# A change to a kernel

A Trainium2 kernel in raw Bass. Each change is traced through the code before it is run; then its result is given, and at the end why.

## The inputs

From the reference program:

~~~python
kernel_name = 'mk_conv_preact_d2_conv_nchw128_r2_3a5c0e'
~~~

The reference program's inputs, by name, type and shape:

~~~text
x: float32 [8, 64, 80, 80]
L0_conv_w_off: float32 [18, 64, 3, 3]
L0_conv_b_off: float32 [18]
L0_conv_w_conv: float32 [64, 64, 3, 3]
L0_conv_b_conv: float32 [64]
L1_conv_gamma: float32 [64]
L1_conv_beta: float32 [64]
L1_conv_w1: float32 [128, 64]
L1_conv_b1: float32 [128]
L1_conv_w2: float32 [64, 128]
L1_conv_b2: float32 [64]
~~~

## The kernel

This version passes the check below. Parts that the changes do not touch are left out, as marked.

~~~python
import itertools
from contextlib import ExitStack
import numpy as np
import concourse.bass as bass
from concourse import mybir
F32 = mybir.dt.float32
BF16 = mybir.dt.bfloat16
F16 = mybir.dt.float16
I32 = mybir.dt.int32
ALU = mybir.AluOpType
ACT = mybir.ActivationFunctionType
AX = mybir.AxisListType
N_IMG, C, H, W = 8, 64, 80, 80
PAIRS = N_IMG // 2
PX = H * W
P = 2 * C
TAPS = 9
GEN = 9
HID = 2 * C
WP = W + 2
HP = H + 2
BAND = 8
BANDS = H // BAND
LAST = PAIRS * BANDS
BPX = BAND * W
TILES = BPX // 128
NT = BANDS * TILES
ROWS = 4
CPX = ROWS * W
CHUNKS = H // ROWS
EPS = 1e-5
ENTRY = 2 * C
IMG_ENTRIES = W + PX
X0 = W + 1
SEG = 16
SPR = W // SEG
SLOTS = P // SEG
NSEG = H * SPR
AHEAD = 64
MAGIC = 12582912.0
STAT = 400
PIECES = 4
PIECE = PX // PIECES
PART = 4
LN_SHIFT = 2.0 ** 30
XBUFS = PAIRS
RING = 3
HALF_NT = NT // 2
ZRING = 3
_COLS = {}
_n = 0
for _name, _w in [("ident", P), ("group", P), ("selz", 12), ("grid", NT * 2), ("blk", 32), ("hash_hi", 32),
                  ("hash_lo", 32), ("tri", H), ("pair", H), ("iota", NSEG), ("place", 2 * SPR), ("one", 1),
                  ("order", SPR), ("lower", GEN * GEN)]:
    _COLS[_name] = (_n, _n + _w)
    _n += _w
N_CONST = _n
def constants():
    c = np.zeros((P, N_CONST), np.float32)
    def put(name, a):
        c[:a.shape[0], _COLS[name][0]:_COLS[name][1]] = a
    put("ident", np.eye(P))
    k = np.arange(P)
    put("group", 0.5 * (k[:, None] // 2 == k[None, :] // 2))
    sel = np.zeros((P, 3, 4))
    for j in range(4):
        for dy in range(3):
            for part in (0, C):
                sel[part + PART * (3 * j + dy):part + PART * (3 * j + dy) + 3, dy, j] = 1.0
    sel = sel.reshape(P, 12)
    put("selz", sel)
    line = np.linspace(-1.0, 1.0, H, dtype=np.float32)
    pixel = np.arange(NT)[None, :] * P + k[:, None]
    put("grid", np.stack([line[pixel // W], line[pixel % W]], -1).reshape(P, NT * 2))
    blk = np.zeros((P, 32))
    blk[k, k // C] = 1.0
    put("blk", blk)
    code = np.random.RandomState(7).randint(1, 1 << 16, C)
    for name, part in (("hash_hi", code // 256 * 256), ("hash_lo", code % 256)):
        m = np.zeros((P, 32))
        m[k, k // C] = np.tile(part, 2)
        put(name, m)
    h = np.arange(H)
    put("tri", (h[:, None] < h[None, :]) * 1.0)
    put("pair", (h[:, None] == h[None, :]) * 1.0 + (h[:, None] + 1 == h[None, :]))
    put("iota", np.tile(np.arange(NSEG), (P, 1)))
    first = h[:, None] * W + np.arange(SPR) * SEG
    put("place", np.concatenate([first, first % W], 1))
    put("one", np.ones((P, 1)))
    put("order", h[:, None] * SPR + np.arange(SPR))
    j = np.arange(GEN)
    put("lower", np.tile((j[None, :] < j[:, None]).reshape(1, -1) * 1.0, (P, 1)))
    return c
class Chain:
    def __init__(self, eng, sem):
        self.eng, self.sem, self.n = eng, sem, 0
    def link(self, ins):
        ins.then_inc(self.sem, 1)
        self.n += 1
        self.eng.wait_ge(self.sem, self.n)
A_LEAD, D_LAG = 12, 14
NORM_IN = A_LEAD + 1
NORM_X1 = BANDS + 2
STAT_SLOTS = (-17, -16, -15, -15)
MAPS = D_LAG + BANDS
FIRST_SLOT, END_SLOT = -NORM_IN - 1, BANDS * (PAIRS - 1) + MAPS + 5
SHIFTS = [3 + 3 * (b % ZRING == 0 and b > 0) + 3 * (b % ZRING == ZRING - 1) + (b == 0) + (b == BANDS - 1) for b in range(BANDS)]
ZFULL = 3000
def shifts_before(i, u):
    return sum(SHIFTS[k % BANDS] if k >= BANDS else 3 for k in range(i) if k % 2 == u)
def inside_all(i):
    return i if 0 <= i < LAST else None
def at_slot(s, offset):
    q, rest = divmod(s - offset, BANDS)
    return q if rest == 0 and 0 <= q < PAIRS else None
def program(nc, x_d, w_off_d, b_off_d, w_conv_d, b_conv_d, gamma_d, beta_d, w1_d, b1_d, w2_d, b2_d, const_d, tables, sums, kmap_d, out_d):
    with ExitStack() as ctx:
        def sb(name, shape, dt=F32):
            return ctx.enter_context(nc.sbuf_tensor(name, shape, dt))
        def sem(name):
            return ctx.enter_context(nc.semaphore(name))
        cst = sb("cst", [P, N_CONST])
        def const(name, rows=P):
            a, b = _COLS[name]
            return cst[0:rows, a:b]
        off_lhs = sb("off_lhs", [P, P])
        selz_h = sb("selz_h", [P, 12], F16)
        b_off_raw = sb("b_off_raw", [P, 2 * TAPS])
        conv_lhs = sb("conv_lhs", [P, 2, TAPS, C], F16)
        conv_scale = sb("conv_scale", [P, 4])
        ident_h = sb("ident_h", [P, P], F16)
        w1_dup = sb("w1_dup", [P, HID])
        w1_gain = sb("w1_gain", [P, 2, HID])
        w2_lhs = sb("w2_lhs", [HID, C])
        vec = sb("vec", [P, 8])
        b_conv, gamma, beta, b1, b2, b_both = (vec[:, k:k + 1] for k in range(6))
        grid_b = const("grid").rearrange("p (t o) -> p t o", o=2)
        hash_lhs = sb("hash_lhs", [P, 2, 32], BF16)
        blk_bf = sb("blk_bf", [P, 32], BF16)
        xb = [sb(f"xb{k}", [P, X0 + PX + 2 * W]) for k in range(XBUFS)]
        g_band = sb("g_band", [P, BPX])
        d_band = sb("d_band", [P, 2, BPX])
        m_band = sb("m_band", [96, BPX])
        e_band = sb("e_band", [P, 2, BPX])
        hid = sb("hid", [P, 2, 2, CPX])
        tok = sb("tok", [P, 2, TILES, 2, C])
        zband = sb("zband", [P, 2, BAND, WP], F16)
        zmoved = sb("zmoved", [P, (ZRING * BAND + 2) * W], F16)
        zeros_h = sb("zeros_h", [P, W], F16)
        zero_rows = sb("zero_rows", [W, C])
        gat = sb("gat", [P, 2, TILES, 2, 2 * ENTRY])
        idx_i = sb("idx_i", [P, NT, 2], I32)
        wgt = sb("wgt", [P, NT * 2, 4])
        wsplit = sb("wsplit", [P, TILES, 2, 2, C], F16)
        wring = sb("wring", [P, 2, RING * BAND + 2, WP], F16)
        xd = sb("xd", [P, 42, 42])
        up = sb("up", [P, BAND, 42])
        hsum = up[:].rearrange("p h w -> p (h w)")[:, 0:BAND * (W // 2)]
        s_band = sb("s_band", [P, BPX], BF16)
        q_band = sb("q_band", [P, BPX], BF16)
        raw = xb[PAIRS - 1]
        at = 0
        w_off_raw = raw[:, at:at + 2 * TAPS * TAPS]
        at += 2 * TAPS * TAPS
        conv_raw = raw[:, at:at + C * TAPS]
        at += C * TAPS
# ... lines 167 to 214 left out
        def windows(dy):
            return bass.AP(patch[:].tensor, patch[:, 0, dy, 0:1].offset,
                           [list(patch[:].ap[0]), [1, 3], [3 * (SEG + 2), SLOTS], [1, SEG]])
        def split_pixels(t):
            return t.rearrange("p j (s w) -> p j s w", s=SLOTS)
        def band_of(buf, b):
            return buf[:, X0 + b * BPX:X0 + (b + 1) * BPX]
        def chunk_of(buf, b, k):
            return buf[:, X0 + (2 * b + k) * CPX:X0 + (2 * b + k + 1) * CPX]
        ps = ctx.enter_context(nc.psum_tensor("ps", [P, 8, 512], F32))
        flat = ps[:, :, :].rearrange("p b n -> p (b n)")
        TURN, CONV, TWO, FFN, SMALL = 0, 2, 4, 6, 7
# ... lines 227 to 256 left out
        def pair_rows(q, u):
            return BANDS // 2 * (q + 1)
        @block.sync
        def _(sp):
            sp.dma_start(cst[:, :], const_d).then_inc(c_in, 16)
            def load_x(q):
                for k in range(PIECES):
                    sp.dma_start(xb[q % XBUFS][:, X0 + k * PIECE:X0 + (k + 1) * PIECE], x_d[q][:, k * PIECE:(k + 1) * PIECE])\
                      .then_inc(x_in[q % XBUFS][k], 16)
# ... lines 266 to 293 left out
            def shift_taps(i):
                b, u = i % BANDS, i % 2
                at = 1 + BAND * (b % ZRING)
                if i < BANDS:
                    sp.wait_ge(z_sb, AHEAD + i + 1)
                    for dx in range(3):
                        sp.dma_start(zfull[dx:P - 16:PART, (1 + b * BAND) * W:(1 + (b + 1) * BAND) * W].rearrange("p (h w) -> p h w", w=W),
                                     zband[dx:P - 16:PART, u, :, dx:dx + W]).then_inc(z_shift[u], 16)
                    return
                copies = [(at, 0, BAND)]
                if b % ZRING == 0 and b > 0:
                    copies.append((1 + BAND * ZRING, 0, 1))
                if b % ZRING == ZRING - 1:
                    copies.append((0, BAND - 1, 1))
                sp.wait_ge(z_sb, AHEAD + i + 1)
                sp.wait_ge(off_ps, AHEAD + (i if b == 0 else i - 1))
                for to, first, rows in copies:
                    for dx in range(3):
                        sp.dma_start(zmoved[dx:P - 16:PART, to * W:(to + rows) * W].rearrange("p (h w) -> p h w", w=W),
                                     zband[dx:P - 16:PART, u, first:first + rows, dx:dx + W]).then_inc(z_shift[u], 16)
                if b == 0:
                    sp.dma_start(zmoved[0:P - 16, 0:W], zeros_h[0:P - 16, :]).then_inc(z_shift[u], 16)
                if b == BANDS - 1:
                    sp.dma_start(zmoved[0:P - 16, (at + BAND) * W:(at + BAND + 1) * W], zeros_h[0:P - 16, :]).then_inc(z_shift[u], 16)
            def store_sums(i):
                q, b = divmod(i, BANDS)
                sp.wait_ge(m_sb, AHEAD + 2 * i + 2)
                if b == 0 and q:
                    sp.wait_ge(maps_in, 16 * 4 * q)
                for k in (2, 1, 0):
                    sp.dma_start(sums[k][:, b * BPX:(b + 1) * BPX], m_band[32 * k:32 * k + 2, :]).then_inc(m_out, 16)
            def store_y(i):
                q, b = divmod(i, BANDS)
                u = i % 2
                sp.wait_ge(y_ok, AHEAD + 2 * i + 2)
                sp.dma_start(out_d[q][:, b * BPX:(b + 1) * BPX], e_band[:, u]).then_inc(y_out[u], 16)
            def load_maps(q):
                sp.wait_ge(m_out, AHEAD + 16 * 3 * BANDS * (q + 1))
                for kind in range(3):
                    sp.dma_start(maps[:, kind], sums[kind].rearrange("i (h w) -> h i w", w=W)).then_inc(maps_in, 16)
                sp.dma_start(below[0:H - 1], sums[1][:, W:PX].rearrange("i (h w) -> h i w", w=W)).then_inc(maps_in, 16)
            def store_counts(q):
                sp.wait_ge(kmap_ok, q + 1)
                sp.dma_start(kmap_d.rearrange("(h w) i -> h (w i)", w=W), kmap_px[:].rearrange("p w i -> p (w i)")).then_inc(kmap_out, 16)
            def special(q):
                sp.wait_ge(lst_ok, q + 1)
                runs_here = sp.value_load(runs[0:1, 0:1], min_val=1, max_val=NSEG // SLOTS)
                before = sp.value_load(runs[0:1, 1:2], min_val=0, max_val=NSEG // SLOTS * PAIRS)
                sp.wait_ge(kmap_out, 16 * (q + 1))
                with sp.Fori(0, runs_here) as i:
                    for slot in range(SLOTS):
                        px = sp.value_load(lst[0:1, bass.ds(i * SLOTS + slot, 1)], min_val=0, max_val=PX - SEG)
                        if slot == 0:
                            sp.wait_ge(r_done, AHEAD + before + i)
                        sp.dma_start(counts_b[slot * SEG:(slot + 1) * SEG, :], kmap_d[bass.ds(px, SEG), :]).then_inc(counts_in, 16)
            for s in range(FIRST_SLOT, END_SLOT):
                a, m = inside_all(s + A_LEAD), inside_all(s - D_LAG)
                if s == -10:
                    load_x(1)
                if s == 0:
                    load_x(2)
                if s == BANDS // 2:
                    sp.wait_ge(ready, 3)
                    sp.wait_ge(off_ps, AHEAD + BANDS)
                    load_x(3)
                if at_slot(s, MAPS) is not None:
                    load_maps(at_slot(s, MAPS))
                if at_slot(s, MAPS + 3) is not None:
                    store_counts(at_slot(s, MAPS + 3))
                if a is not None and a % BANDS == 1 and a > BANDS:
                    shift_taps(a - 1)
                if a is not None:
                    store_tokens(a)
                if m is not None:
                    store_sums(m)
                    store_y(m)
                if a is not None and (a % BANDS > 0 or a == 0):
                    shift_taps(a)
                if at_slot(s, MAPS + 4) is not None:
                    special(at_slot(s, MAPS + 4))
        @block.gpsimd
        def _(pool):
            for counter in (d_ok, z_ps, t_ps, wtok_ok, z_sb, z_high, tok_ok, w_sb, w_ps, x1_ok, m_ps, m_sb, feat_ok, h_sb, f_ps, y_ok, e_ok,
                            r_done, conv_ps, off_ps, *tok_out, m_out, *z_shift, *y_out):
                pool.sem_inc(counter, AHEAD)
            nc.gpsimd.memset(zero_rows[:, :], 0.0).then_inc(pool_zero, 1)
            nc.gpsimd.memset(zeros_h[:, :], 0.0).then_inc(pool_zero, 1)
            nc.gpsimd.memset(zband[:], 0.0).then_inc(pool_zero, 1)
            nc.gpsimd.memset(zmoved[:, :], 0.0).then_inc(pool_zero, 1)
            nc.gpsimd.memset(zfull, 0.0).then_inc(pool_zero, 1)
            nc.gpsimd.memset(wring[:], 0.0).then_inc(pool_zero, 1)
            nc.gpsimd.memset(patch[:], 0.0).then_inc(pool_zero, 1)
            for k in range(PAIRS - 1):
                nc.gpsimd.memset(xb[k][:, 0:X0], 0.0).then_inc(pool_zero, 1)
                nc.gpsimd.memset(xb[k][:, X0 + PX:], 0.0).then_inc(pool_zero, 1)
            pool.wait_ge(table_zero, 16 * 4 * PAIRS)
            for n in range(LAST):
                q, b, u = n // BANDS, n % BANDS, n % 2
                if b == 0:
                    for k in range(2):
                        pool.wait_ge(tok_out[k], AHEAD + 16 * 4 * pair_rows(q, k))
                if b % 5 == 0:
                    pool.wait_ge(idx_ok, 2 * q + b // 5 + 1)
                pool.wait_ge(wtok_ok, AHEAD + n - 1)
                for t in range(TILES):
                    for im in range(2):
                        pool.indirect_dma_start(gat[:, u, t, im, :], None, tables[q][:, :],
                                                bass.IndirectOffsetOnAxis(ap=idx_i[:, b * TILES + t, im:im + 1], axis=0))\
                            .then_inc(gat_in[u], 16)
        @block.scalar
        def _(act):
            own = Chain(act, act_own)
            act.preload_act_table_set("natural_log_exp_and_others")
            act.wait_ge(c_in, 16)
            act.wait_ge(pool_zero, 3)
            def rsqrt_seed(src, mid, dst, given, taken, count):
                act.wait_ge(given, count)
                own.link(nc.scalar.activation(mid, src, ACT.Ln))
                nc.scalar.activation(dst, mid, ACT.Exp, scale=-0.5).then_inc(taken, 1)
# ... lines 413 to 437 left out
            def to_ring(n):
# ... lines 439 to 444 left out
                image = flat[:, TURN * 512:TURN * 512 + BPX].bitcast(F16).rearrange("p (i h w) -> p i h w", i=2, w=W)
                if n % RING == 0 and b > 0:
                    nc.scalar.activation(wring[:, :, 0, 1:1 + W], wring[:, :, RING * BAND, 1:1 + W], ACT.Copy)
                    nc.scalar.activation(wring[:, :, RING * BAND + 1, 1:1 + W], image[:, :, 0, :], ACT.Copy)
# ... lines 449 to 481 left out
            def special(q):
                x, sv = xb[q], svs[:, q % 2]
                act.wait_ge(lst_ok, q + 1)
                act.wait_ge(pool_zero, 7 + 2 * (PAIRS - 1))
                act.wait_ge(ready, 3)
                for u in range(2):
                    act.wait_ge(y_out[u], AHEAD + 16 * pair_rows(q, u))
                runs_here = act.value_load(runs[0:1, 0:1], min_val=1, max_val=NSEG // SLOTS)
                before = act.value_load(runs[0:1, 1:2], min_val=0, max_val=NSEG // SLOTS * PAIRS)
                with act.Fori(0, runs_here) as i:
                    batch = before + i
                    px = []
                    for slot in range(SLOTS):
                        px.append(act.value_load(lst[0:1, bass.ds(i * SLOTS + slot, 1)], min_val=0, max_val=PX - SEG))
                        if slot == 0:
                            act.wait_ge(r_done, AHEAD + before + i)
                        act.wait_ge(lst_ok, q + 1)
                        ins = nc.scalar.activation(patch[:, slot], x[:, bass.ds(px[slot] + X0 - W - 1, 3 * W)].rearrange(
                            "p (r w) -> p r w", w=W)[:, :, 0:SEG + 2], ACT.Identity, bias=sv[:, 8:9], scale=sv[:, 7:8])
                    ins.then_inc(r_act, 1)
                    act.wait_ge(r_dve, batch * 6 + 1)
                    for dy in range(3):
                        ins = nc.scalar.activation(split_pixels(gsq[:, 3 * dy:3 * dy + 3]), windows(dy), ACT.Square)
                    ins.then_inc(r_act, 1)
                    act.wait_ge(r_dve, batch * 6 + 3)
                    nc.scalar.activation(rn[:, 1], rn[:, 0], ACT.Ln, scale=LN_SHIFT).then_inc(ln_r, 1)
                    act.wait_ge(ln_r, batch + 1)
                    nc.scalar.activation(rn[:, 2], rn[:, 1], ACT.Exp, scale=-0.5).then_inc(r_act, 1)
                    act.wait_ge(r_dve, batch * 6 + 4)
                    nc.scalar.activation(sel[:, 0], sim[:, :, :], ACT.Exp).then_inc(r_act, 1)
                    act.wait_ge(r_pe, batch * 4 + 3)
                    for im in range(2):
                        ins = nc.scalar.activation(hid_sp[:, im, :], ps[:, im, 0:P], ACT.Relu, bias=b1)
                    ins.then_inc(r_act, 1)
                    act.wait_ge(r_done, AHEAD + batch + 1)
                    for slot in range(SLOTS):
                        act.dma_start(out_d[q][:, bass.ds(px[slot], SEG)], y_sp[:, slot * SEG:(slot + 1) * SEG]).then_inc(y_fix, 16)
            for s in range(FIRST_SLOT, END_SLOT):
                n, a, m = inside_all(s), inside_all(s + A_LEAD), inside_all(s - D_LAG)
                a1, m1 = inside_all(s + 1 + A_LEAD), inside_all(s + 1 - D_LAG)
                norm, norm_in = at_slot(s, NORM_X1), at_slot(s, -NORM_IN)
                if m is not None:
# ... lines 524 to 542 left out
                if norm is not None:
                    rsqrt_seed(sv[:, 11:12], sv[:, 5:6], sv[:, 12:13], ln_in, ln_out, 2 * norm + 2)
                if m1 is not None:
                    features(m1)
                    own_term(m1)
                if a1 is not None:
                    normalised(a1)
# ... lines 550 to 552 left out
        def _(v):
# ... lines 554 to 560 left out
            v.wait_ge(setup_dve, 4)
            def next_stats(q, first, end):
                for n in range(first, end):
                    v.wait_ge(x_in[q][(n * STAT) // PIECE], 16)
                    ins = nc.vector.bn_stats(stats_a[:, n * 6:(n + 1) * 6], xb[q][:, X0 + n * STAT:X0 + (n + 1) * STAT])
                if end == 16:
                    link(ins)
# ... lines 568 to 580 left out
            def input_norm_begin(q):
                link(nc.vector.bn_aggr(sa[:, 0:2], stats_a[:, :]))
                nc.vector.tensor_copy(sa[:, 18:20], sa[:, 0:2]).then_inc(grp_in_a, 1)
# ... lines 584 to 609 left out
            def late_setup():
                link(nc.vector.tensor_copy(ident_h[:, :], const("ident")))
                link(nc.vector.tensor_reduce(conv_scale[:, 0:1], conv_raw[:, :], AX.X, ALU.max))
                link(nc.vector.tensor_reduce(conv_scale[:, 1:2], conv_raw[:, :], AX.X, ALU.min))
                link(nc.vector.scalar_tensor_tensor(out=conv_scale[:, 0:1], in0=conv_scale[:, 1:2], scalar=-1.0, in1=conv_scale[:, 0:1],
                                                    op0=ALU.mult, op1=ALU.max))
                link(nc.vector.tensor_scalar(conv_scale[:, 2:3], conv_scale[:, 0:1], 1e-30, 1.0 / 256, ALU.max, ALU.mult))
                link(nc.vector.reciprocal(conv_scale[:, 3:4], conv_scale[:, 2:3]))
                dup = conv_dup[:, :].rearrange("p (t a c) -> p t a c", t=TAPS, a=2)
                for a in range(2):
                    ins = nc.vector.tensor_scalar(dup[:, :, a, :], conv_raw[0:C, :].rearrange("p (c t) -> p t c", t=TAPS),
                                                  conv_scale[0:C, 3:4], None, ALU.mult)
                ins.then_inc(ready, 1)
                v.wait_ge(setup_pe, 3)
                turned = flat[:, 0:TAPS * C]
                link(nc.vector.tensor_copy(conv_lhs[:, 0].rearrange("p t c -> p (t c)"), turned))
                link(nc.vector.tensor_tensor(conv_lhs[:, 1].rearrange("p t c -> p (t c)"), turned,
                                             conv_lhs[:, 0].rearrange("p t c -> p (t c)"), ALU.subtract))
                link(nc.vector.tensor_copy(w1_dup[:, :], ps[:, 3, 0:P]))
                nc.vector.memset(xb[PAIRS - 1][:, 0:X0], 0.0)
                nc.vector.memset(xb[PAIRS - 1][:, X0 + PX:], 0.0)
                nc.vector.tensor_copy(w2_lhs[:, :], ps[:, 2, 0:C]).then_inc(ready, 1)
            def low_sums(i):
                v.wait_ge(z_high, AHEAD + i + 1)
                low = zband[C:P, i % 2, :, 1:1 + W].rearrange("p (k r) w -> p k r w", k=2)
                nc.vector.tensor_tensor(low, ps[C:P, TWO:TWO + 2, 0:CPX].rearrange("p k (r w) -> p k r w", w=W), low,
                                        ALU.subtract).then_inc(z_sb, 1)
            def positions(i):
                b = i % BANDS
                t0 = b % (BANDS // 2) * TILES
                v.wait_ge(off_ps, AHEAD + i + 1)
                offs = ps[:, FFN, 0:4 * TILES].rearrange("p (t i o) -> p t i o", i=2, o=2)
                for im in range(2):
                    ins = nc.vector.scalar_tensor_tensor(
                        out=pos[:, 2 * t0:2 * (t0 + TILES), :].rearrange("p (t i) o -> p t i o", i=2)[:, :, im], in0=offs[:, :, im],
                        scalar=1.0 / TAPS, in1=grid_b[:, b * TILES:(b + 1) * TILES, :], op0=ALU.mult, op1=ALU.add)
                ins.then_inc(pos_ok, 1)
                v.wait_ge(pos_ok, i + 1)
            def indices(q, half):
                t0 = half * HALF_NT
                link(nc.vector.tensor_scalar(pos[:], pos[:], 1.0, 0.5 * (W - 1), ALU.add, ALU.mult))
                link(nc.vector.tensor_scalar(cell[:], pos[:], -0.5, 0.0, ALU.add, ALU.max))
                link(nc.vector.tensor_scalar(cell[:], cell[:], float(W - 2), MAGIC, ALU.min, ALU.add))
                link(nc.vector.tensor_scalar(cell[:], cell[:], MAGIC, None, ALU.subtract))
                link(nc.vector.tensor_tensor(tent[:, 0], pos[:], cell[:], ALU.subtract))
                link(nc.vector.tensor_scalar(tent[:, 1], tent[:, 0], 1.0, None, ALU.subtract))
                tf = tent[:].rearrange("p a t o -> p (a t o)")
                link(nc.vector.scalar_tensor_tensor(out=tf, in0=tf, scalar=-1.0, in1=tf, op0=ALU.mult, op1=ALU.min))
                link(nc.vector.tensor_scalar(tent[:], tent[:], 1.0, 0.0, ALU.add, ALU.max))
                link(nc.vector.tensor_scalar(ent[:], cell[:, :, 1], float(W), None, ALU.mult))
                link(nc.vector.tensor_tensor(ent[:], ent[:], cell[:, :, 0], ALU.add))
                for im in range(2):
                    link(nc.vector.tensor_scalar(idx_i[:, t0:t0 + HALF_NT, im], ent[:].rearrange("p (t i) -> p t i", i=2)[:, :, im],
                                                 float(im * IMG_ENTRIES + W), None, ALU.add))
                for dx in range(2):
                    for dy in range(2):
                        ins = nc.vector.tensor_tensor(wgt[:, 2 * t0:2 * (t0 + HALF_NT), 2 * dx + dy], tent[:, dx, :, 0], tent[:, dy, :, 1],
                                                      ALU.mult)
                        if dx + dy < 2:
                            link(ins)
                ins.then_inc(idx_ok, 1)
                v.wait_ge(idx_ok, 2 * q + half + 1)
            def weighted(n, half):
                u, b = n % 2, n % BANDS
                if half == 0:
                    v.wait_ge(gat_in[u], 16 * 2 * TILES * (n // 2 + 1))
                g = gat[:, u].rearrange("p t i (k c) -> p (t i k) c", c=C)[:, 4 * TILES * half:4 * TILES * (half + 1)]
                at = b * 2 * TILES + TILES * half
                wb = wgt[:, at:at + TILES, :].rearrange("p t k -> p (t k)").unsqueeze(2).broadcast_to([P, 4 * TILES, C])
                return nc.vector.tensor_tensor(g, g, wb, ALU.mult)
            def add_columns(n):
                g2 = gat[:, n % 2].rearrange("p t i (k c) -> p (t i) k c", k=2)
                return nc.vector.tensor_tensor(g2[:, :, 0, :], g2[:, :, 0, :], g2[:, :, 1, :], ALU.add)
            def add_rows(n):
                g2 = gat[:, n % 2].rearrange("p t i (k c) -> p (t i) k c", k=2)
                nc.vector.tensor_tensor(g2[:, :, 0, 0:C], g2[:, :, 0, 0:C], g2[:, :, 0, C:2 * C], ALU.add).then_inc(corners_ok, 1)
# ... lines 686 to 743 left out
            def norm_bias(q):
                v.wait_ge(gain_ps, q + 1)
                nc.vector.tensor_scalar(b1_gain[:, q % 2, :], ps[:, FFN:FFN + 2, 0], b1, None, ALU.add).then_inc(bias_ok, 1)
# ... lines 747 to 797 left out
            def marks(q):
                link(nc.vector.tensor_scalar(fl[:, 0], kmap[:], 1.0, None, ALU.is_gt))
                link(nc.vector.tensor_scalar(fl[:, 1], maps[:, 2], 1e-20, None, ALU.is_lt))
                link(nc.vector.tensor_tensor(fl[:, 0], fl[:, 0], fl[:, 1], ALU.max))
                code = maps[:, 1]
                def mark_both():
                    for a in range(2):
                        link(nc.vector.tensor_tensor(fl[:, 0, :, a:W - 1 + a], fl[:, 0, :, a:W - 1 + a], fl[:, 1, :, 0:W - 1], ALU.max))
                def mark_segments(n):
                    link(nc.vector.tensor_reduce(segi[:, n], fl[:, 0].rearrange("p i (s w) -> p i s w", w=SEG), AX.X, ALU.max))
                    return nc.vector.tensor_tensor(seg[:, n], segi[:, n, 0], segi[:, n, 1], ALU.max)
                link(nc.vector.tensor_tensor(fl[:, 1, :, 0:W - 1], code[:, :, 0:W - 1], code[:, :, 1:W], ALU.is_equal))
                mark_both()
                link(mark_segments(0))
                link(nc.vector.tensor_tensor(fl[:, 0], code, below[:], ALU.is_equal))
                for a, b in ((0, 1), (1, 0)):
                    link(nc.vector.tensor_tensor(fl[:, 1, :, 0:W - 1], code[:, :, a:W - 1 + a], below[:, :, b:W - 1 + b], ALU.is_equal))
                    mark_both()
                mark_segments(1).then_inc(sm_dve, 1)
# ... lines 817 to 835 left out
            def listed(q):
                v.wait_ge(sm_pe, 5 * q + 5)
                link(nc.vector.tensor_copy(lst_fb[:, :], ps[0:1, SMALL, 0:NSEG]))
                link(nc.vector.tensor_copy(lst[:, :], lst_fb[:, :]))
                link(nc.vector.tensor_reduce(cum[:, 1:2], ps[0:1, TWO, 0:SPR], AX.X, ALU.add))
                link(nc.vector.tensor_scalar(cum[:, 1:2], cum[:, 1:2], (SLOTS - 1) / 2, 1.0 / SLOTS, ALU.add, ALU.mult))
                link(nc.vector.tensor_scalar(cum[:, 1:2], cum[:, 1:2], MAGIC, MAGIC, ALU.add, ALU.subtract))
                link(nc.vector.tensor_scalar(cum[:, 1:2], cum[:, 1:2], 1.0, None, ALU.max))
                link(nc.vector.tensor_copy(runs[:, 0:1], cum[:, 1:2]))
                link(nc.vector.tensor_copy(runs[:, 1:2], cum[:, 0:1]))
                nc.vector.tensor_tensor(cum[:, 0:1], cum[:, 0:1], cum[:, 1:2], ALU.add).then_inc(lst_ok, 1)
                v.wait_ge(lst_ok, q + 1)
            def special(q):
# ... lines 849 to 851 left out
                with v.Fori(0, runs_here) as i:
                    batch = before + i
                    LINKS = 29
# ... lines 855 to 890 left out
                    for _ in range(2):
                        rlink(nc.vector.tensor_tensor(rn[:, 3], rn[:, 2], rn[:, 2], ALU.mult))
                        rlink(nc.vector.tensor_tensor(rn[:, 3], rn[:, 3], rn[:, 0], ALU.mult))
                        rlink(nc.vector.tensor_scalar(rn[:, 3], rn[:, 3], -0.5, 1.5, ALU.mult, ALU.add))
                        rlink(nc.vector.tensor_tensor(rn[:, 2], rn[:, 2], rn[:, 3], ALU.mult))
                    rlink(nc.vector.tensor_tensor(rn[:, 4], rn[:, 5], rn[:, 2], ALU.mult))
                    nc.vector.tensor_tensor(sim[:].rearrange("p i j -> p j i"), rn[:, 4],
                                            rn[:, 2, GEN // 2, :].unsqueeze(1).broadcast_to([P, GEN, 2]), ALU.mult).then_inc(r_dve, 1)
                    v.wait_ge(r_dve, batch * 6 + 4)
                    s_i = sim[:].unsqueeze(2).broadcast_to([P, 2, GEN, GEN])
                    s_j = sim[:].unsqueeze(3).broadcast_to([P, 2, GEN, GEN])
                    rlink(nc.vector.tensor_tensor(cmp[:, 0], s_i, s_j, ALU.is_gt))
                    rlink(nc.vector.tensor_tensor(cmp[:, 1], s_i, s_j, ALU.is_equal))
                    low = const("lower")
                    for im in range(2):
                        rlink(nc.vector.tensor_tensor(cmp[:, 1, im].rearrange("p a b -> p (a b)"),
                                                      cmp[:, 1, im].rearrange("p a b -> p (a b)"), low, ALU.mult))
                    rlink(nc.vector.tensor_tensor(cmp[:, 0], cmp[:, 0], cmp[:, 1], ALU.add))
                    rlink(nc.vector.tensor_reduce(sel[:, 1], cmp[:, 0], AX.X, ALU.add))
                    v.wait_ge(counts_in, (batch + 1) * (16 * SLOTS))
                    rlink(nc.vector.tensor_tensor(sel[:, 2], sel[:, 1],
                                                  counts_b[:, :].unsqueeze(2).broadcast_to([P, 2, GEN]), ALU.is_lt))
                    v.wait_ge(r_act, batch * 5 + 4)
                    rlink(nc.vector.tensor_tensor(sel[:, 3], sel[:, 2], sel[:, 0], ALU.mult))
                    rlink(nc.vector.tensor_reduce(dent[:, 0], sel[:, 3], AX.X, ALU.add))
                    rlink(nc.vector.tensor_scalar(dent[:, 1], dent[:, 0], 1e-8, None, ALU.add))
                    rlink(nc.vector.reciprocal(dent[:, 0], dent[:, 1]))
                    rlink(nc.vector.tensor_tensor(sel[:, 4], sel[:, 3], dent[:, 0].unsqueeze(2).broadcast_to([P, 2, GEN]), ALU.mult))
                    nc.vector.tensor_copy(wrep[:].rearrange("p j i c -> p i j c"),
                                          sel[:, 4].unsqueeze(3).broadcast_to([P, 2, GEN, C])).then_inc(r_dve, 1)
                    v.wait_ge(r_pe, batch * 4 + 2)
                    for dy, bank in enumerate((0, 1, TWO)):
                        ins = nc.vector.tensor_tensor(split_pixels(prod[:, 3 * dy:3 * dy + 3, :]),
                                                      split_pixels(ps[:, bank, 0:3 * P].rearrange("p (j w) -> p j w", w=P)), windows(dy),
                                                      ALU.mult)
                        if dy == 2:
                            rlink(ins)
                    rlink(nc.vector.tensor_reduce(agg0, prod[:].rearrange("p j w -> p w j"), AX.X, ALU.add))
                    nc.vector.tensor_tensor(agg0, agg0, agg1[:, :], ALU.add).then_inc(r_dve, 1)
                    v.wait_ge(r_dve, batch * 6 + 6)
                    for slot in range(SLOTS):
                        part = slice(slot * SEG, (slot + 1) * SEG)
                        v.wait_ge(lst_ok, q + 1)
                        ins = nc.vector.scalar_tensor_tensor(out=agg1[:, part], in0=x[:, bass.ds(starts[slot] + X0, SEG)], scalar=b_both,
                                                             in1=agg0[:, part], op0=ALU.add, op1=ALU.add)
                    rlink(ins)
                    assert k_own[0] == LINKS, k_own
                    v.wait_ge(r_pe, batch * 4 + 4)
                    nc.vector.tensor_tensor(y_sp[:, :], ps[:, TWO, 0:P], agg1[:, :], ALU.add).then_inc(r_done, 1)
                    v.wait_ge(y_fix, (batch + 1) * (16 * SLOTS))
                nc.vector.memset(done_mark[:, 0:1], 0.0).then_inc(pair_done, 1)
            next_stats(0, 0, 16)
            setup_offsets()
            for s in range(FIRST_SLOT, END_SLOT):
                n, a, m, r = inside_all(s), inside_all(s + A_LEAD), inside_all(s - D_LAG), inside_all(s - 2)
                m1, i1 = inside_all(s + 1 - D_LAG), inside_all(s + A_LEAD - 3)
                norm, norm_in = at_slot(s, NORM_X1), at_slot(s, -NORM_IN)
                if s == 0:
                    late_setup()
                if at_slot(s, MAPS + 2) is not None:
                    counts(at_slot(s, MAPS + 2))
                if at_slot(s, MAPS + 4) is not None:
                    ranked(at_slot(s, MAPS + 4))
                if n is not None:
                    link(weighted(n, 0))
                    link(weighted(n, 1))
                if i1 is not None:
                    positions(i1)
                if n is not None:
                    link(add_columns(n))
                    add_rows(n)
                if r is not None:
                    residual(r)
                if norm is not None:
                    variance(svs[:, norm % 2], SMALL, grp_out, ln_in, norm + 1)
                if norm_in is not None:
                    variance(sa, SMALL, grp_out_a, ln_in_a, norm_in + 1)
                if at_slot(s, NORM_X1 + 1) is not None:
                    norm_bias(at_slot(s, NORM_X1 + 1))
                if at_slot(s, MAPS + 1) is not None:
                    spread(at_slot(s, MAPS + 1))
                if at_slot(s, MAPS + 3) is not None:
                    chosen(at_slot(s, MAPS + 3))
                if n is not None:
                    low_part(n)
                if m is not None:
                    output(m, 0)
                if m1 is not None:
                    if m1 % BANDS == 0:
                        downsample(m1)
                    if m1 % BANDS < BANDS - 1:
                        downsample(m1 + 1)
                    difference(m1)
                if norm is not None:
                    norm_scale(norm)
                if norm_in is not None:
                    input_norm_end(norm_in)
                if a is not None:
                    low_sums(a)
                if m is not None:
                    output(m, 1)
                if r is not None:
                    measure(r)
                    if r % BANDS == BANDS - 1:
                        norm_begin(r // BANDS)
                if norm is not None:
                    norm_gain(norm)
                if at_slot(s, MAPS) is not None:
                    extremes(at_slot(s, MAPS))
                if at_slot(s, MAPS + 2) is not None:
                    marks(at_slot(s, MAPS + 2))
                for k, offset in enumerate(STAT_SLOTS):
                    if at_slot(s, offset) is not None and at_slot(s, offset) > 0:
                        next_stats(at_slot(s, offset), 4 * k, 4 * k + 4)
                if at_slot(s, -NORM_IN - 1) is not None:
                    input_norm_begin(at_slot(s, -NORM_IN - 1))
                if i1 is not None and i1 % 5 == 4:
                    indices(i1 // BANDS, i1 % BANDS // 5)
                if at_slot(s, MAPS + 4) is not None:
                    listed(at_slot(s, MAPS + 4))
                    special(at_slot(s, MAPS + 4))
        @block.tensor
        def _(pe):
            pe.wait_ge(c_in, 16)
            ident = const("ident")
            pe.wait_ge(ready, 1)
            read = {TURN: None, TWO: None, FFN: None, SMALL: None}
            def take(bank):
                if read[bank]:
                    pe.wait_ge(*read[bank])
            def late_setup():
                pe.wait_ge(ready, 2)
                take(TURN)
                for t in range(TAPS):
                    ins = nc.tensor.transpose(ps[:, t // 8, (t % 8) * C:(t % 8 + 1) * C], conv_dup[:, t * P:(t + 1) * P],
                                              const("ident", C)[:, 0:C])
                ins.then_inc(setup_pe, 1)
                nc.tensor.transpose(ps[:, 3, 0:P], w1_raw[:, :, :].rearrange("p a c -> p (a c)"), ident).then_inc(setup_pe, 1)
                nc.tensor.transpose(ps[:, 2, 0:C], w2_raw[:, :], const("ident", C)[:, 0:C]).then_inc(setup_pe, 1)
                pe.wait_ge(ready, 3)
            def group_mean(t, taken, given, count, seen, seen_count):
                pe.wait_ge(taken, count)
                take(SMALL)
                nc.tensor.matmul(ps[:, SMALL, 0:2], const("group"), t[:, 18:20], start=True, stop=True).then_inc(given, 1)
                read[SMALL] = (seen, seen_count)
            def gain_bias(q):
                sv = svs[:, q % 2]
                pe.wait_ge(norm_b, q + 1)
                take(FFN)
                take(SMALL)
                for im in range(2):
                    a = slice(im * C, (im + 1) * C)
                    ins = nc.tensor.matmul(ps[:, FFN + im, 0:1], w1_dup[a, :], sv[a, 16:17], start=True, stop=True)
                ins.then_inc(gain_ps, 1)
                read[FFN] = read[SMALL] = (bias_ok, q + 1)
            def partial_sums(i):
                pe.wait_ge(g_ok, i + 1)
                take(TWO)
                for k in range(2):
                    ins = nc.tensor.matmul(ps[:, TWO + k, 0:CPX], off_lhs[:, :], g_band[:, k * CPX:(k + 1) * CPX],
                                           start=True, stop=True)
                ins.then_inc(z_ps, 1)
                read[TWO] = (z_sb, AHEAD + i + 1)
            def tokens(i):
                pe.wait_ge(g_ok, i + 1)
                take(TURN)
                for t in range(TILES):
                    ins = nc.tensor.transpose(ps[:, TURN + t // 4, (t % 4) * P:(t % 4 + 1) * P], g_band[:, t * P:(t + 1) * P], ident)
                ins.then_inc(t_ps, 1)
                read[TURN] = (tok_ok, AHEAD + i + 1)
            def offsets(i):
                b = i % BANDS
                for u in range(2):
                    pe.wait_ge(z_shift[u], AHEAD + 16 * shifts_before(i + 1 if b == BANDS - 1 else i + 2, u))
                take(FFN)
                moved, top = (zfull, b * BAND) if i < BANDS else (zmoved, b % ZRING * BAND)
                for n in range(TILES):
                    for dy in range(3):
                        at = (top + dy) * W + n * P
                        ins = nc.tensor.matmul(ps[:, FFN, 4 * n:4 * n + 4], moved[:, at:at + P], selz_h[:, 4 * dy:4 * dy + 4],
                                               start=(dy == 0), stop=(dy == 2))
                ins.then_inc(off_ps, 1)
                read[FFN] = (pos_ok, i + 1)
# ... lines 1074 to 1083 left out
            def convolve(n, k):
                b = n % BANDS
                first = 1 + BAND * (n % RING) + k * ROWS
                if k == 1 and b < BANDS - 1:
                    pe.wait_ge(w_sb, AHEAD + n + 2)
                else:
                    pe.wait_ge(w_sb, AHEAD + n + 1)
                if k == 0:
                    pe.wait_ge(x1_ok, AHEAD + n)
                order = (4, 0, 1, 2, 3, 5, 6, 7, 8)
                for a in range(2):
                    for t in order:
                        dy, dx = t // 3, t % 3
                        lo = 1 if b == 0 and k == 0 and dy == 0 else 0
                        hi = ROWS - 1 if b == BANDS - 1 and k == 1 and dy == 2 else ROWS
                        for im in range(2):
                            ins = nc.tensor.matmul(ps[im * C:(im + 1) * C, CONV + k, lo * W:hi * W], conv_lhs[:, a, t, :],
                                                   wring[:, im, first - 1 + dy + lo:first - 1 + dy + hi, dx:dx + W],
                                                   start=(a == 0 and t == order[0]), stop=(a == 1 and t == order[-1]))
                ins.then_inc(conv_ps, 1)
            def hidden(i, k):
# ... lines 1105 to 1113 left out
            def second(i, k):
                pe.wait_ge(h_sb, AHEAD + 2 * i + k + 1)
                take(FFN)
                for im in range(2):
                    ins = nc.tensor.matmul(ps[im * C:(im + 1) * C, FFN, 0:CPX], w2_lhs[:, :], hid[:, k, im, :], start=True, stop=True)
                ins.then_inc(f_ps, 1)
                read[FFN] = (y_ok, AHEAD + 2 * i + k + 1)
# ... lines 1121 to 1130 left out
            def small_step(q, step):
                pe.wait_ge(sm_dve, 5 * q + step)
                take(SMALL)
                if step == 1:
                    nc.tensor.transpose(ps[0:4, SMALL, 0:H], mm[:, 0:4], const("ident", H)[:, 0:H]).then_inc(sm_pe, 1)
                    read[SMALL] = (sm_dve, 5 * q + 2)
                elif step == 2:
                    nc.tensor.matmul(ps[0:H, SMALL, 0:4], const("one", 4).broadcast_to([4, H]), diag[:, 0:4], start=True, stop=True).then_inc(sm_pe, 1)
                    read[SMALL] = (kmap_ok, q + 1)
                elif step == 3:
                    nc.tensor.matmul(ps[0:H, SMALL, 0:SPR], const("ident", H)[:, 0:H], seg[:, 0], start=True, stop=False)
                    nc.tensor.matmul(ps[0:H, SMALL, 0:SPR], const("pair", H), seg[:, 1], start=False, stop=True).then_inc(sm_pe, 1)
                    read[SMALL] = (sm_dve, 5 * q + 4)
                elif step == 4:
                    nc.tensor.matmul(ps[0:H, SMALL, 0:SPR], const("tri", H), seg[:, 2], start=True, stop=True)
                    nc.tensor.matmul(ps[0:H, SMALL, SPR:2 * SPR], const("one", H).broadcast_to([H, H]), seg[:, 2],
                                     start=True, stop=True).then_inc(sm_pe, 1)
                    read[SMALL] = (sm_dve, 5 * q + 5)
                elif step == 5:
                    take(TWO)
                    for part, bank in ((0, SMALL), (1, TWO + 1)):
                        for n in range(SPR):
                            nc.tensor.matmul(ps[:, bank, 0:NSEG], place[:, part, n:n + 1].broadcast_to([H, P]), hot[:, n, :],
                                             start=(n == 0), stop=(n == SPR - 1))
                    nc.tensor.matmul(ps[0:1, TWO, 0:SPR], const("one", H), seg[:, 2], start=True, stop=True).then_inc(sm_pe, 1)
            def special(q):
                take(TURN)
                take(FFN)
                pe.wait_ge(lst_ok, q + 1)
                runs_here = pe.value_load(runs[0:1, 0:1], min_val=1, max_val=NSEG // SLOTS)
                before = pe.value_load(runs[0:1, 1:2], min_val=0, max_val=NSEG // SLOTS * PAIRS)
                with pe.Fori(0, runs_here) as i:
                    batch = before + i
                    pe.wait_ge(r_act, batch * 5 + 2)
                    pe.wait_ge(r_dve, batch * 6 + 2)
                    pe.wait_ge(lst_ok, q + 1)
                    for j in range(GEN):
                        nc.tensor.matmul(ps[:, FFN, 2 * j:2 * j + 2], prod[:, j, :], const("blk")[:, 0:2], start=True, stop=True)
                    for j in range(GEN):
                        ins = nc.tensor.matmul(ps[:, FFN, 2 * GEN + 2 * j:2 * GEN + 2 * j + 2], gsq[:, j, :],
                                               const("blk")[:, 0:2], start=True, stop=True)
                    ins.then_inc(r_pe, 1)
                    pe.wait_ge(r_dve, batch * 6 + 5)
                    pe.wait_ge(lst_ok, q + 1)
                    for j in range(GEN):
                        ins = nc.tensor.matmul(ps[:, (0, 1, TWO)[j // 3], (j % 3) * P:(j % 3 + 1) * P],
                                               wrep[:, j].rearrange("p i c -> p (i c)"), ident, start=True, stop=True)
                    ins.then_inc(r_pe, 1)
                    pe.wait_ge(r_dve, batch * 6 + 6)
                    pe.wait_ge(lst_ok, q + 1)
                    for im in range(2):
                        a = slice(im * C, (im + 1) * C)
                        ins = nc.tensor.matmul(ps[:, im, 0:P], w1_dup[a, :], agg0[a, :], start=True, stop=True)
                    ins.then_inc(r_pe, 1)
                    pe.wait_ge(r_act, batch * 5 + 5)
                    pe.wait_ge(lst_ok, q + 1)
                    for im in range(2):
                        ins = nc.tensor.matmul(ps[im * C:(im + 1) * C, TWO, 0:P], w2_lhs[:, :], hid_sp[:, im, :], start=True, stop=True)
                    ins.then_inc(r_pe, 1)
                    pe.wait_ge(r_done, AHEAD + batch + 1)
            for s in range(FIRST_SLOT, END_SLOT):
                n, c1, c0 = inside_all(s), inside_all(s - 2), inside_all(s - 1)
                a, m, i = inside_all(s + A_LEAD), inside_all(s - D_LAG), inside_all(s + A_LEAD - 2)
                norm, norm_in = at_slot(s, NORM_X1), at_slot(s, -NORM_IN)
                if s == 0:
                    late_setup()
                if m is not None:
                    hidden(m, 0)
                if m is not None:
                    pixel_sums(m, 0)
                if c1 is not None:
                    convolve(c1, 1)
                if norm is not None:
                    group_mean(svs[:, norm % 2], grp_in, grp_out, norm + 1, ln_in, 2 * norm + 1)
                if norm_in is not None:
                    group_mean(sa, grp_in_a, grp_out_a, norm_in + 1, ln_in_a, norm_in + 1)
                if at_slot(s, NORM_X1 + 1) is not None:
                    gain_bias(at_slot(s, NORM_X1 + 1))
                if at_slot(s, MAPS + 1) is not None:
                    small_step(at_slot(s, MAPS + 1), 1)
                if at_slot(s, MAPS + 3) is not None:
                    small_step(at_slot(s, MAPS + 3), 3)
                if m is not None:
                    hidden(m, 1)
                    second(m, 0)
                if a is not None:
                    tokens(a)
                if m is not None:
                    pixel_sums(m, 1)
                if a is not None:
                    partial_sums(a)
                if n is not None:
                    turn_back(n)
                if m is not None:
                    second(m, 1)
                if c0 is not None:
                    convolve(c0, 0)
                if i is not None and at_slot(s, MAPS + 4) is None:
                    offsets(i)
                if at_slot(s, MAPS + 1) is not None:
                    small_step(at_slot(s, MAPS + 1), 2)
                if at_slot(s, MAPS + 3) is not None:
                    small_step(at_slot(s, MAPS + 3), 4)
                if at_slot(s, MAPS + 4) is not None:
                    small_step(at_slot(s, MAPS + 4), 5)
                    special(at_slot(s, MAPS + 4))
                    if i is not None:
                        offsets(i)
_INS = ["x", "L0_conv_w_off", "L0_conv_b_off", "L0_conv_w_conv", "L0_conv_b_conv", "L1_conv_gamma", "L1_conv_beta",
        "L1_conv_w1", "L1_conv_b1", "L1_conv_w2", "L1_conv_b2"]
def kernel(**inputs):
    import concourse.bacc as bacc
    from concourse.bass_utils import run_bass_kernel_spmd as run
    nc = bacc.Bacc("TRN2", target_bir_lowering=False, num_devices=1)
    arrays, args = {}, []
    for name in _INS:
        a = np.ascontiguousarray(inputs[name])
        if name == "x":
            a = a.reshape(PAIRS, P, PX)
        arrays[name] = a
        args.append(nc.dram_tensor(name, a.shape, F32, kind="ExternalInput").ap())
    arrays["consts"] = constants()
    args.append(nc.dram_tensor("consts", (P, N_CONST), F32, kind="ExternalInput").ap())
    args.append([nc.dram_tensor(f"table{q}", (2 * IMG_ENTRIES, ENTRY), F32).ap() for q in range(PAIRS)])
    args.append(nc.dram_tensor("sums", (3, 2, PX), F32).ap())
    args.append(nc.dram_tensor("kmap_d", (PX, 2), F32).ap())
    out = nc.dram_tensor("y", (PAIRS, P, PX), F32, kind="ExternalOutput").ap()
    program(nc, *args, out)
    r = run(nc, [arrays], core_ids=[0])
    return r.results[0]["y"].reshape(N_IMG, C, H, W)
~~~

## The check

Each version is built for the chip and then run in the instruction-level simulator with its race detector on. The run must end, and the outputs must be finite and agree with the reference within bounds. A version can fail by a data race, a semaphore race, a deadlock, NaN or inf, wrong values, a read of memory that it has not written, or a refusal by the build. The simulator fills memory that was never written with NaN and refuses most reads of bytes that still belong to an earlier tile.

## Change 1, to the kernel above

~~~diff
--- before.py
+++ after.py
@@ -102,12 +102,17 @@
 NORM_IN = A_LEAD + 1
 NORM_X1 = BANDS + 2
 STAT_SLOTS = (-17, -16, -15, -15)
+FIRST_STATS = -4
 MAPS = D_LAG + BANDS
 FIRST_SLOT, END_SLOT = -NORM_IN - 1, BANDS * (PAIRS - 1) + MAPS + 5
 SHIFTS = [3 + 3 * (b % ZRING == 0 and b > 0) + 3 * (b % ZRING == ZRING - 1) + (b == 0) + (b == BANDS - 1) for b in range(BANDS)]
 ZFULL = 3000
 def shifts_before(i, u):
     return sum(SHIFTS[k % BANDS] if k >= BANDS else 3 for k in range(i) if k % 2 == u)
+def offset_bands(s):
+    early = {-2: (6, 7), -1: (8, 9)}.get(s, (s + A_LEAD - 4,) if 0 <= s + A_LEAD - 4 < 6 else ())
+    i = s + A_LEAD - 2
+    return early + ((i,) if BANDS <= i < LAST else ())
 def inside_all(i):
     return i if 0 <= i < LAST else None
 def at_slot(s, offset):
@@ -348,7 +353,7 @@
                         sp.dma_start(counts_b[slot * SEG:(slot + 1) * SEG, :], kmap_d[bass.ds(px, SEG), :]).then_inc(counts_in, 16)
             for s in range(FIRST_SLOT, END_SLOT):
                 a, m = inside_all(s + A_LEAD), inside_all(s - D_LAG)
-                if s == -10:
+                if s == -7:
                     load_x(1)
                 if s == 0:
                     load_x(2)
@@ -943,7 +948,7 @@
             setup_offsets()
             for s in range(FIRST_SLOT, END_SLOT):
                 n, a, m, r = inside_all(s), inside_all(s + A_LEAD), inside_all(s - D_LAG), inside_all(s - 2)
-                m1, i1 = inside_all(s + 1 - D_LAG), inside_all(s + A_LEAD - 3)
+                m1 = inside_all(s + 1 - D_LAG)
                 norm, norm_in = at_slot(s, NORM_X1), at_slot(s, -NORM_IN)
                 if s == 0:
                     late_setup()
@@ -954,8 +959,8 @@
                 if n is not None:
                     link(weighted(n, 0))
                     link(weighted(n, 1))
-                if i1 is not None:
-                    positions(i1)
+                for i in offset_bands(s - 1):
+                    positions(i)
                 if n is not None:
                     link(add_columns(n))
                     add_rows(n)
@@ -1000,12 +1005,15 @@
                 if at_slot(s, MAPS + 2) is not None:
                     marks(at_slot(s, MAPS + 2))
                 for k, offset in enumerate(STAT_SLOTS):
-                    if at_slot(s, offset) is not None and at_slot(s, offset) > 0:
+                    if at_slot(s, offset) is not None and at_slot(s, offset) > 1:
                         next_stats(at_slot(s, offset), 4 * k, 4 * k + 4)
+                if s == FIRST_STATS:
+                    next_stats(1, 0, 16)
                 if at_slot(s, -NORM_IN - 1) is not None:
                     input_norm_begin(at_slot(s, -NORM_IN - 1))
-                if i1 is not None and i1 % 5 == 4:
-                    indices(i1 // BANDS, i1 % BANDS // 5)
+                for i in offset_bands(s - 1):
+                    if i % 5 == 4:
+                        indices(i // BANDS, i % BANDS // 5)
                 if at_slot(s, MAPS + 4) is not None:
                     listed(at_slot(s, MAPS + 4))
                     special(at_slot(s, MAPS + 4))
@@ -1190,7 +1198,7 @@
                     pe.wait_ge(r_done, AHEAD + batch + 1)
             for s in range(FIRST_SLOT, END_SLOT):
                 n, c1, c0 = inside_all(s), inside_all(s - 2), inside_all(s - 1)
-                a, m, i = inside_all(s + A_LEAD), inside_all(s - D_LAG), inside_all(s + A_LEAD - 2)
+                a, m = inside_all(s + A_LEAD), inside_all(s - D_LAG)
                 norm, norm_in = at_slot(s, NORM_X1), at_slot(s, -NORM_IN)
                 if s == 0:
                     late_setup()
@@ -1225,8 +1233,9 @@
                     second(m, 1)
                 if c0 is not None:
                     convolve(c0, 0)
-                if i is not None and at_slot(s, MAPS + 4) is None:
-                    offsets(i)
+                if at_slot(s, MAPS + 4) is None:
+                    for i in offset_bands(s):
+                        offsets(i)
                 if at_slot(s, MAPS + 1) is not None:
                     small_step(at_slot(s, MAPS + 1), 2)
                 if at_slot(s, MAPS + 3) is not None:
@@ -1234,7 +1243,7 @@
                 if at_slot(s, MAPS + 4) is not None:
                     small_step(at_slot(s, MAPS + 4), 5)
                     special(at_slot(s, MAPS + 4))
-                    if i is not None:
+                    for i in offset_bands(s):
                         offsets(i)
 _INS = ["x", "L0_conv_w_off", "L0_conv_b_off", "L0_conv_w_conv", "L0_conv_b_conv", "L1_conv_gamma", "L1_conv_beta",
         "L1_conv_w1", "L1_conv_b1", "L1_conv_w2", "L1_conv_b2"]
~~~

### Trace

1. The hunks in order.
- `FIRST_STATS = -4`: a new slot constant.
- `offset_bands(s)`: new schedule of band numbers for `offsets`, `positions`, `indices`.
- SP: `load_x(1)` moves from slot -10 to -7; touches `xb[1]`, `x_in[1][k]`.
- DVE: `i1` removed.
- DVE: `positions(i)` over `offset_bands(s - 1)`; touches bank FFN, `pos`, `off_ps`, `pos_ok`.
- DVE: statistics of pair 1 leave `STAT_SLOTS` and run whole at slot -4 (`stats_a`, `xb[1]`); `indices` follows the new schedule (`pos`, `idx_i`, `wgt`, `idx_ok`).
- PE: `i` removed; `offsets` runs over `offset_bands(s)` in both branches (FFN, `z_shift`, `zfull`, `zmoved`).

2. The schedule in numbers. `A_LEAD = 12`, `FIRST_SLOT = -14`, `MAPS = 24`. The default term is `s + 8` in 0..5, so s = -8..-3 gives bands 0..5. The second term `i = s + 10 >= 10` starts at s = 0.
- PE: s=-8: 0, …, s=-3: 5, s=-2: (6, 7), s=-1: (8, 9), s=0: 10, …, s=29: 39.
- DVE, one slot later: s=-7: 0, …, s=-2: 5, s=-1: (6, 7), s=0: (8, 9), s=1: 10, …, s=30: 39.
Before the change PE ran band i at s = i - 10. Bands 0..5 come two slots later, 6 two later, 7 and 8 one later, 9 and onward unchanged. Each band appears once and ascending, so the counts of `off_ps`, `pos_ok` and `idx_ok` per band stay as they were.

3. Do two `offsets` in one slot overwrite FFN before it is read? `offsets(6)` ends with `read[FFN] = (pos_ok, i + 1)`, that is 7, and `offsets(7)` begins with `take(FFN)`. PE therefore stands in its slot -2 until DVE has run `positions(6)`. The bank is protected; what remains is whether DVE can get there.

4. Can DVE reach `positions(6)` while PE is held in slot -2? It lies in DVE slot -1. DVE slot -2 holds `positions(5)` (`off_ps >= AHEAD + 6`, PE slot -3) and `low_sums(10)`, which needs `z_high` and so `partial_sums(10)`; PE issues that in slot -2 ahead of the `offsets` loop. In DVE slot -1 `n` is None, and `positions(6)` comes first, needing `off_ps >= AHEAD + 7`, given by `offsets(6)`. It raises `pos_ok` to 7, PE runs `offsets(7)`, and `positions(7)` passes. `offsets(7)` also waits on `z_shift` for bands below 9; SP issued `shift_taps(8)` at slot -4. No cycle.

5. The pair (8, 9). PE slot -1: `tokens(11)`, `partial_sums(11)`, `offsets(8)` after `pos_ok >= 8`, then `offsets(9)` after `pos_ok >= 9`. `positions(8)` is in DVE slot 0, behind two earlier calls:
- `late_setup()`, which contains `v.wait_ge(setup_pe, 3)`;
- `link(weighted(0, 0))` and `link(weighted(0, 1))`.

6. `late_setup` first. The three `then_inc(setup_pe, 1)` printed are in PE's `late_setup`, called under `if s == 0:` at the head of PE slot 0. PE reaches slot 0 only after `offsets(9)` of slot -1. The chain:
- PE: `offsets(9)` does `take(FFN)` = `pe.wait_ge(pos_ok, 9)`.
- `pos_ok` reaches 9 only in `positions(8)`, DVE slot 0.
- DVE slot 0 begins with `late_setup()`, halted at `v.wait_ge(setup_pe, 3)`.
- `setup_pe` is raised by transposes that follow `offsets(9)` in PE's stream.
The wait `pe.wait_ge(pos_ok, 9)` is a sequencer wait earlier in PE's program than those transposes, so they are never issued. The cycle is closed by program order on both engines and does not depend on timing.

7. Could another line raise `setup_pe` to 3 earlier? The printed PE block opens with waits on `c_in` and `ready` only, and its omitted ranges are function bodies between `offsets` and `small_step`. DVE reads `turned = flat[:, 0:TAPS * C]`, `ps[:, 3, 0:P]` and `ps[:, 2, 0:C]` after the wait, exactly the outputs of the three incrementing groups, so 3 counts those three. `setup_pe` is absent from the list raised by `AHEAD`. In the passing version PE slot -1 held only `offsets(9)`, whose `take(FFN)` needed `positions(8)` in DVE slot -1 (`i1 = s + 9`), ahead of `late_setup`. The change moves that read behind the wait, and the deadlock is certain.

8. Is something met before that halt? `load_x(1)` at -7. The old test `at_slot(s, offset) > 0` ran pair 1 at slots -7, -6, -5, -5; now `next_stats(1, 0, 16)` runs at slot -4, and `at_slot(-4, -14)` = 1 calls `input_norm_begin(1)` straight after it. Each trip waits `x_in[1][(n * 400) // 1600]`: piece 0 for n = 0..3, piece 3 for n = 12..15, each read lying inside its piece. `end == 16` links the last `bn_stats` before `bn_aggr`. The earlier `bn_aggr` of pair 0 was linked at slot -14. SP reaches slot -7 after `shift_taps(4)`, which needs `low_sums(4)` of DVE slot -8, well before slot -4. Pairs 2 and 3 keep slots 3..5 and 13..15. Closed by the waits on `x_in` and the link.

9. `zfull` for bands 0..9. `shift_taps(i)` with `i < BANDS` waits on `z_sb` alone and writes disjoint rows, so later `offsets` reads collide with nothing. `shift_taps(10)` is issued at SP slot -1 and waits `off_ps >= AHEAD + 10`, that is `offsets(9)`; SP joins the halt there, and `load_x(2)` at slot 0 is never issued.

10. `pos` reuse. `indices(0, 0)` runs at DVE slot -3 after `positions(4)`, and ends with `v.wait_ge(idx_ok, 1)` before `positions(5)` at slot -2 rewrites `t0 = 0`. Bands 6 and 7 write tile ranges 5..9 and 10..14, disjoint, each followed by `v.wait_ge(pos_ok, i + 1)`. Ordered.

11. The gathers. Pool's n = 0 waits on `tok_out` for the ten bands of pair 0 and on `idx_ok >= 1`; both arrive before the halt, so `weighted(0, ·)` is not the cause, and DVE never gets as far as it. `indices(0, 1)` would come at the end of DVE slot 0 and is never issued.

12. Other users of FFN in slots -8..-1. `second` starts at m = 0, slot 14, and `gain_bias` at slot 13; neither is reached. `setup_offsets`, `variance`, `input_norm_end`, `normalised`, `store_tokens` and ScalarE's loop body are left out, and nothing here rests on them.

13. Weighing. The moved load, the gathered statistics and the first paired slot are each closed by a printed wait. No new buffer or operand form appears. The cycle of step 6, PE on `pos_ok >= 9` and DVE on `setup_pe >= 3`, occurs on every schedule at the passage from slot -1 to slot 0, and no race was found ahead of it. The version is expected to deadlock.

Verdict before the run: it deadlocks (chance of passing: 3 in 100).

### Result

The version deadlocked.

~~~text
DeadlockException: Deadlock detected!
simulate(): machine quiescent with 43 timeline(s) still parked — deadlock:
  core 0 I-10844: parked on SemWait { wait: SyncWait { sync_type: semaphore, id: 149, ant_name: Some("pos_ok"), wait_mode: sem_ge_imm, wait_value: Some(9), wait_reg: None }, receive_overhead_ns: 29 }
  core 0 I-1704: parked on SemWait { wait: SyncWait { sync_type: semaphore, id: 155, ant_name: Some("wtok_ok"), wait_mode: sem_ge_imm, wait_value: Some(65), wait_reg: None }, 
~~~

## Trying a fix

Step 6 found this. The message's `pos_ok` wait for 9 is PE's `take(FFN)` in `offsets(9)`. Its `wtok_ok` wait for 65 is Pool at n = 2, a consequence. The message is cut there. `positions(8)` must precede `late_setup`, so band 8 moves one slot earlier.

~~~diff
--- before.py
+++ after.py
@@ -111,5 +111,5 @@
     return sum(SHIFTS[k % BANDS] if k >= BANDS else 3 for k in range(i) if k % 2 == u)
 def offset_bands(s):
-    early = {-2: (6, 7), -1: (8, 9)}.get(s, (s + A_LEAD - 4,) if 0 <= s + A_LEAD - 4 < 6 else ())
+    early = {-3: (5, 6), -2: (7, 8), -1: (9,)}.get(s, (s + A_LEAD - 4,) if 0 <= s + A_LEAD - 4 < 6 else ())
     i = s + A_LEAD - 2
     return early + ((i,) if BANDS <= i < LAST else ())
~~~

`positions(8)` now runs in DVE slot -1, before `late_setup`, so `offsets(9)` passes. The pairs (5, 6) and (7, 8) wait only for `positions(5)` and `positions(7)`, each first in its DVE slot. The shifts for band 8 need `low_sums(9)` of slot -3. Order and counts stay, and `indices(0, 0)` still precedes `positions(5)`. The remaining risk is a fault in left-out lines or in the moved load that the halt hid; it weighs little. Chance of passing: 88 in 100.

The patched version passed the check.

The run confirms that the cycle is gone and no second fault appeared; no chip run was made. The patch cures: no wait is added, pairing stays, band 6 keeps one slot of its delay and band 8 none. "wait only for `positions(5)` and `positions(7)`" is false: `offsets(5)` and `offsets(7)` also wait for `positions(4)` and `positions(6)`, and all for `z_shift`. Calling the second wait Pool's was a guess over left-out lines.

## Why change 1 failed

A wait such as `pe.wait_ge(pos_ok, 9)` holds back everything after it in its engine's program. In the original kernel the same waits stood, but `i1 = s + 9` ran `positions(8)` in slot -1, ahead of `late_setup`. The Trainium skill, in "Debugging Trainium Hangs", names unsatisfiable semaphore waits as a cause of hangs, so a chip would hang too (not run).

The trace in hindsight. Step 6 decided it. One claim is false: step 12 says that nothing rests on the left-out parts it lists, yet steps 4 and 11 do, and step 7 does too. Step 7 inferred the count of `setup_pe` from the printed increments, with `setup_offsets` left out; the deadlock and the repair agree with it. Step 4 rested on the left-out source of `z_high`, step 11 on the left-out `store_tokens`. The first is settled, as PE got past `offsets(8)`; the second is likely, as Pool, the likely holder of the second printed wait, was beyond n = 0 and n = 1. The patched version keeps the moved load and statistics of step 8.

To carry over. When a schedule change shifts the slot in which one engine releases a buffer, such as a PSUM bank, or in which another waits for that release, list every wait that now precedes the release in that engine's program, one-time setup calls included, and check that none needs, directly or through other engines, an instruction that the producer issues after it waits for the release.
